# A change to a kernel

A Trainium2 kernel in Tile for eight cores. Each change is traced through the code before it is run; then its result is given, and at the end why.

## The inputs

From the reference program:

~~~python
kernel_name = 'mk_seq_preln_d1_jaxref_r4_b9e82a'
~~~

The reference program's inputs, by name, type and shape, before any split over the cores:

~~~text
L0_attn_qz: bfloat16 [4, 1024, 256]
L0_attn_ternary_factor_u: bfloat16 [1024, 256]
L0_attn_ternary_factor_v: bfloat16 [1024, 256]
L0_ffn_wq: bfloat16 [256, 256]
L0_ffn_wk: bfloat16 [256, 256]
L0_ffn_wv: bfloat16 [256, 256]
L0_ffn_wo: bfloat16 [256, 256]
L0_ffn_w1: bfloat16 [256, 1024]
L0_ffn_w2: bfloat16 [1024, 256]
L0_ffn_w3: bfloat16 [256, 1024]
L0_ffn_attn_norm_w: bfloat16 [256]
L0_ffn_ff_norm_w: bfloat16 [256]
L0_ffn_moe_norm_w: bfloat16 [256]
L0_ffn_router_w: bfloat16 [256, 8]
L0_ffn_ew1: bfloat16 [8, 256, 256]
L0_ffn_ew2: bfloat16 [8, 256, 256]
L0_ffn_ew3: bfloat16 [8, 256, 256]
~~~

## The kernel

This version passes the check below. Parts that the changes do not touch are left out, as marked.

~~~python
import ml_dtypes
import numpy as np
import concourse.bass as bass
from concourse import mybir
from concourse.replica_groups import get_cc_xor_peer_info
BF = mybir.dt.bfloat16
F32 = mybir.dt.float32
ACTF = mybir.ActivationFunctionType
OP = mybir.AluOpType
AX = mybir.AxisListType
EPS = 1e-5
NEG = -30000.0
SAFE = (75.0 / (0.25 * 256.0 * 1.03)) ** 2
def input_shard_spec():
    return {
        "L0_attn_qz": (("core_a", "core_b"), None, None),
        "L0_attn_ternary_factor_u": ("hbm", None),
        "L0_attn_ternary_factor_v": ("hbm", None),
    }
def _tables():
    kc = np.zeros((128, 1024), np.float32)
    qc = np.zeros((2, 128, 512), np.float32)
    for i in range(4):
        kc[32 * i + 16, :] = 1.0
        for j in range(4):
            kc[32 * i + 17 + j, 512 + 128 * j : 512 + 128 * (j + 1)] = 1.0
            qc[0, 32 * i + 17 + j, 128 * j : 128 * (j + 1)] = NEG
    mask = np.where(np.arange(128)[None, :] > np.arange(128)[:, None], NEG, 0.0)
    b16 = ml_dtypes.bfloat16
    return kc, qc.astype(b16), mask.astype(b16)
def kernel(tc, ins, outs):
# ... lines 32 to 43 left out
    with ExitStack() as es:
        sb = es.enter_context(tc.sbuf_pool(name="sb", bufs=1))
# ... lines 46 to 48 left out
        def psF():
            return ps.tile([128, 1024], F32, name="F", tag="F", bufs=3)
        def psT():
            return ps.tile([128, 8, 128], BF, name="T", tag="F", bufs=3)
        def psT_f32():
            return ps.tile([128, 512], F32, name="Tf", tag="F", bufs=3)
        def psA():
            return ps.tile([128, 512], F32, name="A", tag="A", bufs=1)
        def psB():
            return ps.tile([128, 512], F32, name="B", tag="B", bufs=1)
        half = nc.sync.partition_id() % 2
        xl = sb.tile([128, 8, 256], BF, name="xl")
        xv = x[0].rearrange("(j two p) d -> two p j d", two=2, p=128)
        uf = sb.tile([128, 4, 256], BF, name="uf")
        vf = sb.tile([128, 4, 256], BF, name="vf")
# ... lines 64 to 68 left out
        recv = sb.tile([128, 8, 256], BF, name="recv")
        gath = sb.tile([128, 7, 4, 256], BF, name="gath")
        ident = sb.tile([128, 128], BF, name="ident")
# ... lines 72 to 74 left out
        tri = sb.tile([128, 128], BF, name="tri")
# ... lines 76 to 78 left out
        mhalf = sb.tile([128, 4], F32, name="mhalf")
        nc.vector.memset(mhalf[:], -0.5)
        def rsqrt(o, i, scale, n):
            nc.gpsimd.tensor_scalar(o, i, scale, EPS, OP.mult, OP.add)
            nc.gpsimd.tensor_tensor(o, o, mhalf[:, 0:n], OP.pow)
        def ln_stats(src, mv):
            st = wk.tile([128, 6], F32, name="bn")
            nc.vector.bn_stats(out=st[:], in_=src)
            nc.vector.bn_aggr(out=mv, in_=st[:])
        def busy(n, out, lhsT, rhs):
            for _ in range(n):
                nc.tensor.matmul(out, lhsT=lhsT, rhs=rhs, start=True, stop=True)
        fTt = sb.tile([128, 2, 2, 512], BF, name="fTt", tag="r12")
        fT = {"u": fTt[:, 0, :, :], "v": fTt[:, 1, :, :]}
        z = sb.tile([128, 8, 256], BF, name="z", tag="r4")
        mv1 = sb.tile([128, 8, 2], F32, name="mv1")
        rs1 = sb.tile([128, 8], F32, name="rs1")
        nm1 = sb.tile([128, 8], F32, name="nm1")
        zT = sb.tile([128, 2, 1024], BF, name="zT", tag="r5")
        table = sb.tile([128, 1], F32, name="table")
        every = {mybir.EngineType.PE, mybir.EngineType.Activation, mybir.EngineType.DVE, mybir.EngineType.Pool}
        with tc.manual_schedule(engines=every):
# ... lines 101 to 117 left out
            for hh in range(2):
# ... lines 119 to 123 left out
                for i in range(4):
# ... lines 125 to 128 left out
                    else:
                        nc.vector.tensor_scalar(z[:, t, :], xl[:, t, :], mv1[:, t, 0:1], rs1[:, t : t + 1],
                                                OP.subtract, OP.mult)
                for i in range(4):
                    t = 4 * hh + i
# ... lines 134 to 138 left out
        def late(ins_):
            tc.add_manual_dep(ins_.ins, xd.ins.name,
                              mybir.DependencyInfo(mybir.DependencyClass.Sync, mybir.DependencyReason.DATA),
                              reason="weights after the tokens")
        def wload(name, k, n, t=None):
            if t is None:
                t = sb.tile([128, k, n], BF, name="w_" + name)
            late(nc.sync.dma_start(out=t[:, :, :], in_=ins["L0_ffn_" + name].rearrange("(k p) n -> p k n", p=128)))
            return t
        wqk = sb.tile([128, 2, 2, 256], BF, name="wqk", tag="r14")
# ... lines 149 to 152 left out
        kc = sb.tile([128, 512], BF, name="kc")
        late(nc.sync.dma_start(out=kc[:], in_=kc_d[:]))
        kb = sb.tile([128, 1], F32, name="kb")
        late(nc.sync.dma_start(out=kb[:], in_=kb_d[:]))
        qc = sb.tile([128, 512], BF, name="qc")
        late(nc.sync.dma_start(out=qc[:], in_=qc_d[bass.ds(half, 1)].rearrange("o p q -> (o p) q")))
        cmask = sb.tile([128, 128], BF, name="cmask")
        late(nc.sync.dma_start(out=cmask[:], in_=mk_d[:]))
        bones = sb.tile([128, 128], F32, name="bones")
        late(nc.sync.dma_start(out=bones[:], in_=bo_d[:]))
        identf = sb.tile([128, 128], F32, name="identf")
        late(nc.sync.dma_start(out=identf[:], in_=id_d[:]))
        wop = sb.tile([128, 4, 256], BF, name="wop")
        nc.gpsimd.memset(wop[:], 0.0)
        wo_v = ins["L0_ffn_wo"].rearrange("(g i d) n -> i d g n", g=4, i=4)
        for i in range(4):
            late(nc.sync.dma_start(out=wop[32 * i : 32 * i + 16, :, :], in_=wo_v[i]))
        nw = {}
        for nm in ("attn_norm_w", "ff_norm_w", "moe_norm_w"):
            t = sb.tile([128, 256], BF, name=nm)
            late(nc.sync.dma_start(out=t[:], in_=ins["L0_ffn_" + nm][:].partition_broadcast(128)))
            nw[nm] = t
        wqp = sb.tile([128, 2, 16, 32], BF, name="wqp")
        wkp = sb.tile([128, 2, 16, 32], BF, name="wkp")
        nc.gpsimd.memset(wqp[:], 0.0)
        nc.gpsimd.memset(wkp[:], 0.0)
        nc.gpsimd.tensor_copy(wqp[:, :, :, 0:16], wq_r.rearrange("p k (h d) -> p k h d", d=16))
        nc.gpsimd.tensor_copy(wkp[:, :, :, 0:16], wk_r.rearrange("p k (h d) -> p k h d", d=16))
        cnt = [0]
        def evict(o, i):
            cnt[0] += 1
            if cnt[0] % 2:
                nc.vector.tensor_copy(o, i)
            else:
                nc.scalar.copy(out=o, in_=i)
        UT = sb.tile([128, 4, 1024], BF, name="UT", tag="r1")
        VT = sb.tile([128, 4, 1024], BF, name="VT", tag="r2")
        Ut = sb.tile([128, 4, 8, 128], BF, name="Ut", tag="r3")
        Vt = sb.tile([128, 4, 8, 128], BF, name="Vt", tag="r9")
        def proj(dst, nm, hp, eng):
            F = psF()
            for n in range(2):
                for k in range(2):
                    nc.tensor.matmul(F[:, n * 512 : (n + 1) * 512], lhsT=fT[nm][:, k, hp * 128 : (hp + 1) * 128],
                                     rhs=zT[:, k, n * 512 : (n + 1) * 512], start=(k == 0), stop=(k == 1))
            if eng == "a":
                nc.scalar.copy(out=dst[:, hp, :], in_=F[:])
            else:
                nc.vector.tensor_copy(dst[:, hp, :], F[:])
        def projN(dst, nm, hp):
            F = psF()
            for t in range(8):
                for k in range(2):
                    nc.tensor.matmul(F[:, t * 128 : (t + 1) * 128], lhsT=zT[:, k, t * 128 : (t + 1) * 128],
                                     rhs=fT[nm][:, k, hp * 128 : (hp + 1) * 128], start=(k == 0), stop=(k == 1))
            nc.vector.tensor_copy(dst[:, hp, :, :].rearrange("p t r -> p (t r)"), F[:])
        def natT(dst, src, hp):
            nc.sync.dma_start_transpose(out=dst[:, hp, :, :], in_=src[:, hp, :])
        v1T = sb.tile([128, 4, 1024], BF, name="v1T", tag="r7")
        v2T = sb.tile([128, 4, 1024], BF, name="v2T", tag="r8")
        part1 = sb.tile([128, 1024], F32, name="part1", tag="r6")
        pairs = []
        for hp in range(4):
            for ti, th in enumerate((1, 0)):
                order = (0, 2, 4, 6) if ti == 0 else (4, 6, 0, 2)
                for pos, st in enumerate(order):
                    pairs.append((hp, th, st, ti, pos))
        live, sgT, acc, quad = {}, {}, {}, {}
        DIRECT = (6, 13, 20, 27, len(pairs) - 1)
        def do_F(p, j):
            hp, th, st, ti, pos = pairs[p]
            F = psF()
            for a in range(2):
                nc.tensor.matmul(F[:, a * 512 : (a + 1) * 512],
                                 lhsT=UT[a * 64 : (a + 1) * 64, hp, (st + j) * 128 : (st + j + 1) * 128],
                                 rhs=VT[a * 64 : (a + 1) * 64, hp, th * 512 : (th + 1) * 512],
                                 start=True, stop=True)
            if j == 0:
                if p % 2 == 0:
                    quad[0] = sb.tile([128, 2, 2, 2, 512], BF, name="sg", tag="e%d" % (p // 2 % 3))
# ... lines 233 to 235 left out
            if j == 1 and p not in DIRECT:
                t = wk.tile([128, 2, 2, 4, 128], BF, name="sgT", tag="sgT", bufs=5)
                nc.sync.dma_start_transpose(out=t[:].rearrange("p u a c s -> p (u a c) s"),
                                            in_=sg.rearrange("p u a t -> p (u a t)"))
                sgT[p] = lambda a, tt: t[:, :, a, tt, :]
        def do_FT(p, j):
            hp, th, st, ti, pos = pairs[p]
            F = psF()
            for c in range(2):
                tt = 2 * j + c
                for a in range(2):
                    nc.tensor.matmul(F[:, a * 512 + c * 256 : a * 512 + (c + 1) * 256],
                                     lhsT=VT[a * 64 : (a + 1) * 64, hp, (th * 4 + tt) * 128 : (th * 4 + tt + 1) * 128],
                                     rhs=UT[a * 64 : (a + 1) * 64, hp, st * 128 : (st + 2) * 128],
                                     start=True, stop=True)
            if j == 0:
                t = wk.tile([128, 2, 2, 512], BF, name="sgD", tag="sgT", bufs=5)
                sgT[p] = lambda a, tt: t[:, tt // 2, a, (tt % 2) * 256 : (tt % 2) * 256 + 256]
                sgT[p, 0] = t
            nc.scalar.activation(sgT[p, 0][:, j, :, :].rearrange("p a n -> p (a n)"), F[:], ACTF.Sigmoid,
                                 scale=1.0 / 1024.0)
        def do_v2(p):
            hp, th, st, ti, pos = pairs[p]
            if pos == 0:
                acc["v2"] = psA()
            A = acc["v2"]
            for j in range(2):
                for a in range(2):
                    nc.tensor.matmul(A[a * 64 : (a + 1) * 64, :], lhsT=Ut[:, hp, st + j, a * 64 : a * 64 + 64],
                                     rhs=live[p][:, j, a, :], start=(pos == 0 and j == 0), stop=(pos == 3 and j == 1))
            if pos == 3:
                nc.vector.tensor_copy(v2T[:, hp, th * 512 : (th + 1) * 512], A[:])
        def do_v1(p):
# ... lines 269 to 271 left out
            B = acc["v1"]
# ... lines 273 to 278 left out
            if pos % 2:
                c0 = (st // 4) * 512
                if ti == 0:
                    nc.vector.tensor_copy(part1[:, c0 : c0 + 512], B[:])
                else:
                    nc.vector.tensor_tensor(v1T[:, hp, c0 : c0 + 512], B[:], part1[:, c0 : c0 + 512], OP.add)
        Gs = sb.tile([128, 8, 256], BF, name="Gs", tag="r10")
        xg = sb.tile([128, 8, 256], F32, name="xg", tag="r11")
        xr = xg
        x2 = sb.tile([128, 8, 256], F32, name="x2", tag="r1")
        def do_G(t0):
            G = ps.tile([128, 2, 256], F32, name="G", tag="F", bufs=3)
# ... lines 291 to 298 left out
            nc.scalar.activation(Gs[:, sl, :], G[:], ACTF.Copy, scale=1.0 / 1024.0)
            dst, addend = (x2, xr) if t0 < 4 else (xg, xl)
            nc.vector.scalar_tensor_tensor(out=dst[:, sl, :], in0=G[:], scalar=1.0 / 1024.0, in1=addend[:, sl, :],
                                           op0=OP.mult, op1=OP.add)
        def send(src_q):
            for arm in tc.SwitchCoreId([mybir.EngineType.Pool]):
                pr = get_cc_xor_peer_info(arm.logical, 1, node_id_4=arm.node_id_4)
                cc.remote_dma(recv[:, 4 * (1 - src_q) : 4 * (1 - src_q) + 4, :], Gs[:, 4 * src_q : 4 * src_q + 4, :],
                              remote_sem=cc.sems[src_q], pid=pr.peer_pid, routing_id=pr.peer_routing_id,
                              dma_engine_mask=pr.peer_dma_mask)
        flag = sb.tile([128, 1], mybir.dt.int32, name="flag")
        gsum = sb.tile([128, 4], F32, name="gsum")
        gmx = sb.tile([128, 1], F32, name="gmx")
        def bound(st):
            if st < 2:
                for g in (2 * st, 2 * st + 1):
# ... lines 315 to 320 left out
                    gm = wk.tile([128, 128], F32, name="gm", tag="gm", bufs=2)
                    nc.vector.tensor_tensor(gm[:], gq[:, 0:128], bones[:], OP.mult)
                    nc.vector.tensor_tensor(gm[:], gm[:], gq[:, 128:256], OP.mult)
                    nc.vector.tensor_reduce(gsum[:, g : g + 1], gm[:], AX.X, OP.add)
            elif st == 2:
                gq = psT_f32()
                nc.tensor.matmul(gq[:, 0:4], lhsT=bones[:], rhs=gsum[:], start=True, stop=True)
                nc.vector.tensor_reduce(gmx[:], gq[:, 0:4], AX.X, OP.max)
            else:
                gq = psT_f32()
                nc.tensor.matmul(gq[0:1, 0:128], lhsT=gmx[:], rhs=identf[:], start=True, stop=True)
                nc.vector.tensor_reduce(gmx[0:1, :], gq[0:1, 0:128], AX.X, OP.max)
                nc.vector.tensor_scalar(gmx[0:1, :], gmx[0:1, :], SAFE, None, OP.is_le)
                nc.vector.tensor_scalar(flag[0:1, :], gmx[0:1, :], -1.0, 1.0, OP.mult, OP.add)
        LAG = 4
        NP = len(pairs)
        extra = {}
        for hp in range(1, 4):
            b0 = 8 * (hp - 1)
            extra[b0 + 2] = lambda hp=hp: proj(UT, "u", hp, "v")
            extra[b0 + 3] = lambda hp=hp: proj(VT, "v", hp, "v")
            if hp == 2:
                extra[b0 + 5] = lambda hp=hp: natT(Ut, UT, hp)
            else:
                extra[b0 + 5] = lambda hp=hp: projN(Ut, "u", hp)
            extra[b0 + 6] = lambda hp=hp: natT(Vt, VT, hp)
        for st, p in enumerate((25, 26, 27, 28)):
            extra[p] = lambda st=st: bound(st)
        with tc.manual_schedule(engines={mybir.EngineType.PE, mybir.EngineType.SP}):
            proj(UT, "u", 0, "v")
            proj(VT, "v", 0, "a")
            for p in range(NP + LAG):
# ... lines 353 to 366 left out
                if p == NP - 1:
                    warm = sb.tile([128, 1], BF, name="warm")
# ... lines 369 to 375 left out
                if p == NP - 2 + LAG:
                    do_G(6)
        ew = {}
        for n, nm in enumerate(("ew1", "ew3", "ew2")):
            t = sb.tile([128, 8, 2, 256], BF, name=nm, tag="e%d" % n)
            for e4 in range(2):
                nc.sync.dma_start(out=t[:, 4 * e4 : 4 * e4 + 4], in_=ins["L0_ffn_" + nm][4 * e4 : 4 * e4 + 4].rearrange(
                    "e (k p) n -> p e k n", p=128))
            ew[nm] = t
        w1 = wload("w1", 2, 1024)
        w3 = wload("w3", 2, 1024)
# ... lines 387 to 389 left out
        )
        unsafe = nc.values_load(flag[0:1, 0:1], engines=[mybir.EngineType.PE, mybir.EngineType.DVE],
                                min_val=0, max_val=1)
        send(1)
        cc.wait_inc(cc.sems[1], 16, acquire=[recv[:, 0:4, :]])
        z2 = sb.tile([128, 8, 256], BF, name="z2", tag="r4")
        z2f = sb.tile([128, 4, 256], F32, name="z2f", tag="r6")
        z2l = sb.tile([128, 4, 256], BF, name="z2l", tag="r13")
        mv2 = sb.tile([128, 8, 2], F32, name="mv2")
        rs2 = sb.tile([128, 8], F32, name="rs2")
        nm2 = sb.tile([128, 8], F32, name="nm2")
        xz = sb.tile([128, 4, 256], F32, name="xz", tag="r7")
        def ln2_stats(t0):
            sl = slice(t0, t0 + 2)
            for t in (t0, t0 + 1):
                ln_stats(x2[:, t, :], mv2[:, t, :])
            rsqrt(rs2[:, sl], mv2[:, sl, 1], 1.0, 2)
        def ln2_x(t0):
            sl = slice(t0, t0 + 2)
            nc.vector.tensor_tensor(x2[:, sl, :], xg[:, sl, :], recv[:, sl, :], OP.add)
        def ln2_z(t0, act):
            sl = slice(t0, t0 + 2)
            if act:
                nc.vector.scalar_tensor_tensor(out=nm2[:, sl], in0=mv2[:, sl, 0], scalar=-1.0, in1=rs2[:, sl],
                                               op0=OP.mult, op1=OP.mult)
            for t in (t0, t0 + 1):
                if act:
                    nc.scalar.activation(z2[:, t, :], x2[:, t, :], ACTF.Identity, bias=nm2[:, t : t + 1],
                                         scale=rs2[:, t : t + 1])
                else:
                    nc.vector.tensor_scalar(z2[:, t, :], x2[:, t, :], mv2[:, t, 0:1], rs2[:, t : t + 1],
                                            OP.subtract, OP.mult)
        every = {mybir.EngineType.PE, mybir.EngineType.DVE, mybir.EngineType.Activation, mybir.EngineType.Pool}
        with tc.manual_schedule(engines=every):
            for i in range(2):
                nc.vector.tensor_tensor(xr[:, 2 * i : 2 * i + 2, :], xl[:, 2 * i : 2 * i + 2, :],
                                        recv[:, 2 * i : 2 * i + 2, :], OP.add)
            do_G(0)
            ln2_stats(0)
            do_G(2)
        send(0)
        cc.wait_inc(cc.sems[0], 16, acquire=[recv[:, 4:8, :]])
        ps_ctx.__exit__(None, None, None)
        ps = es.enter_context(tc.psum_pool(name="ps2", bufs=1, reuse_waits="tile"))
        def psS():
            return ps.tile([128, 2, 512], F32, name="S", tag="S", bufs=2)
        hn = [0]
        def tagH():
            hn[0] += 1
            return "H%d" % (hn[0] % 2)
        def psH(tag=None):
            return ps.tile([128, 512], F32, name="H", tag=tag or tagH(), bufs=1)
        def psT():
            return ps.tile([128, 8, 128], BF, name="T", tag=tagH(), bufs=1)
        def psA():
            return ps.tile([128, 512], F32, name="A", tag="A", bufs=1)
        def psB():
            return ps.tile([128, 512], F32, name="B", tag="B", bufs=1)
        z2T = sb.tile([128, 2, 1024], BF, name="z2T", tag="r5")
        z2lT = sb.tile([128, 2, 512], BF, name="z2lT", tag="r14")
        KT = sb.tile([128, 4, 1024], BF, name="KT", tag="r2")
        QT = sb.tile([128, 4, 512], BF, name="QT", tag="r12")
        vp = sb.tile([128, 8, 16, 32], BF, name="vp", tag="r9")
        nc.gpsimd.memset(vp[:], 1.0)
        def ln2_T(t0, eng):
            tp = psT()
            for i in range(2):
                for k in range(2):
                    nc.tensor.transpose(tp[:, 2 * k + i, :], z2[:, t0 + i, k * 128 : (k + 1) * 128], ident[:])
            o, i_ = z2T[:, :, t0 * 128 : (t0 + 2) * 128], tp[:, 0:4, :].rearrange("p (k i) s -> p k (i s)", k=2)
            if eng:
                nc.scalar.copy(out=o, in_=i_)
            else:
                nc.vector.tensor_copy(o, i_)
        def ln2_f(t0):
            sl = slice(t0, t0 + 2)
            nc.vector.scalar_tensor_tensor(out=nm2[:, sl], in0=mv2[:, sl, 0], scalar=-1.0, in1=rs2[:, sl],
                                           op0=OP.mult, op1=OP.mult)
            for t in (t0, t0 + 1):
                nc.scalar.activation(z2f[:, t, :], x2[:, t, :], ACTF.Identity, bias=nm2[:, t : t + 1],
                                     scale=rs2[:, t : t + 1])
        def ln2_low(t0):
            for t in (t0, t0 + 1):
                nc.gpsimd.tensor_tensor(z2l[:, t, :], z2f[:, t, :], z2[:, t, :], OP.subtract)
        def ln2_xz():
            for t in range(4):
                nc.gpsimd.tensor_tensor(xz[:, t, :], x2[:, t, :], z2f[:, t, :], OP.add)
        def heads(wt, hh, g2, put):
            F = psS()
            for n in range(2):
                g = 2 * g2 + n
                for k in range(2):
                    nc.tensor.matmul(F[:, n, :], lhsT=wt[:, k, 4 * g : 4 * g + 4, :].rearrange("p h d -> p (h d)"),
                                     rhs=z2T[:, k, hh * 512 : (hh + 1) * 512], start=(k == 0), stop=(k == 1))
            put(slice(2 * g2, 2 * g2 + 2), F)
        def put_q(gs, F):
            nc.vector.tensor_tensor(QT[:, gs, :], F[:], qc[:].unsqueeze(1).to_broadcast([128, 2, 512]), OP.add)
        def put_k0(gs, F):
            nc.scalar.activation(KT[:, gs, 0:512], F[:], ACTF.Identity, bias=kb[:])
        def put_k1(gs, F):
            nc.vector.tensor_tensor(KT[:, gs, 512:1024], F[:], kc[:].unsqueeze(1).to_broadcast([128, 2, 512]), OP.add)
        def vproj(t0):
            F = psS()
            for i in range(4):
                for k in range(2):
                    nc.tensor.matmul(F[:, i // 2, (i % 2) * 256 : (i % 2) * 256 + 256],
                                     lhsT=z2T[:, k, (t0 + i) * 128 : (t0 + i + 1) * 128],
                                     rhs=wv[:, k, :], start=(k == 0), stop=(k == 1))
            nc.scalar.copy(out=vp[:, t0 : t0 + 4, :, 0:16], in_=F[:].rearrange("p b (i h d) -> p (b i) h d", i=2, d=16))
        def lowT():
            tp = psT()
            for k in range(2):
                for i in range(4):
                    nc.tensor.transpose(tp[:, 4 * k + i, :], z2l[:, i, k * 128 : (k + 1) * 128], ident[:])
            nc.vector.tensor_copy(z2lT[:], tp[:].rearrange("p (k i) s -> p k (i s)", k=2))
        gbc = sb.tile([128, 8, 512], BF, name="gbc", tag="r8")
        gateb = sb.tile([128, 4, 8], BF, name="gateb")
        def router():
            lg = psH()
            for i in range(4):
                n = 0
# ... lines 511 to 516 left out
            lmax = sb.tile([128, 4], F32, name="lmax")
            nc.vector.tensor_reduce(lmax[:], lgv, AX.X, OP.max)
            ev = sb.tile([128, 4, 8], F32, name="ev")
            nc.vector.tensor_tensor(ev[:], lgv, lmax[:].unsqueeze(2).to_broadcast([128, 4, 8]), OP.subtract)
            nc.scalar.activation(ev[:], ev[:], ACTF.Exp)
            esum = sb.tile([128, 4], F32, name="esum")
            nc.vector.tensor_reduce(esum[:], ev[:], AX.X, OP.add)
            nc.vector.reciprocal(esum[:], esum[:])
            top = sb.tile([128, 4, 8], F32, name="top")
            rep = sb.tile([128, 4, 8], F32, name="rep")
# ... lines 527 to 531 left out
            gate = sb.tile([128, 4, 8], F32, name="gate")
            nc.vector.tensor_tensor(gate[:], ev[:], rep[:], OP.subtract)
            nc.vector.tensor_tensor(gateb[:], gate[:], esum[:].unsqueeze(2).to_broadcast([128, 4, 8]), OP.mult)
        def gates():
            for q in range(4):
                gp = psS()
                for u in range(2):
                    e = 2 * q + u
                    for i in range(4):
                        nc.tensor.matmul(gp[:, u, i * 128 : (i + 1) * 128],
                                         lhsT=gateb[:, i, e : e + 1].to_broadcast([128, 128]),
                                         rhs=ident[:], start=True, stop=True)
                if q % 2:
                    nc.vector.tensor_scalar(gbc[:, 2 * q : 2 * q + 2, :], gp[:], 0.5, None, OP.mult)
                else:
                    nc.scalar.activation(gbc[:, 2 * q : 2 * q + 2, :], gp[:], ACTF.Copy, scale=0.5)
        def row_maxima():
            mx = wk.tile([128, 4, 16], F32, name="mx", tag="mx", bufs=1)
            mpad = wk.tile([128, 16, 32], BF, name="mpad", tag="mpad", bufs=1)
            nc.vector.memset(mpad[:], 0.0)
            for j in range(4):
                n = (j + 1) * 128
                for g in range(4):
                    keys = KT[:, g, :].rearrange("p (w k) -> p w k", w=2)
                    F = [psS() for _ in range(2 if j < 2 else 4)]
                    for i in range(4):
                        rows = slice(32 * i, 32 * i + 32)
                        q = QT[rows, g, j * 128 : n]
                        if j < 2:
                            nc.tensor.matmul(F[i // 2][:, i % 2, 0 : 2 * n].rearrange("p (w k) -> p w k", w=2), lhsT=q,
                                             rhs=keys[rows, :, 0:n], start=True, stop=True, tile_position=(32 * i, 0))
                        else:
                            for w in range(2):
                                nc.tensor.matmul(F[i][:, w, 0:n], lhsT=q, rhs=keys[rows, w, 0:n],
                                                 start=True, stop=True, tile_position=(32 * i, 0))
                        if j < 2 and i % 2:
                            v = F[i // 2][:, :, j * 128 : n]
                            nc.vector.tensor_tensor(v, v, cmask[:].unsqueeze(1).to_broadcast([128, 2, 128]), OP.add)
                            nc.vector.tensor_reduce(mx[:, j, 4 * g + i - 1 : 4 * g + i + 1], F[i // 2][:, :, 0 : 2 * n],
                                                    AX.X, OP.max)
                        elif j >= 2:
                            v = F[i][:, 0, j * 128 : n]
                            nc.vector.tensor_tensor(v, v, cmask[:], OP.add)
                            nc.vector.tensor_reduce(mx[:, j, 4 * g + i : 4 * g + i + 1], F[i][:, :, 0:n], AX.XY, OP.max)
                nc.vector.tensor_scalar(mpad[:, :, 16], mx[:, j, :], -1.0, None, OP.mult)
                tp = psT()
                for g in range(4):
                    nc.tensor.transpose(tp[:, g, :], mpad[:, 4 * g : 4 * g + 4, :].rearrange("p h d -> p (h d)"), ident[:])
                nc.vector.tensor_tensor(QT[:, :, j * 128 : (j + 1) * 128], QT[:, :, j * 128 : (j + 1) * 128],
                                        tp[:, 0:4, :], OP.add)
        oT = sb.tile([128, 4, 512], BF, name="oT", tag="r10")
        pvs, Ps = {}, {}
        def att_S(st, pairwise=False):
            F = [psS() for _ in range(2)]
            rows = ((0, 1), (2, 3)) if pairwise else ((0, 1, 2, 3),)
            for w, (g, j, q0, n, off, _, _), i4 in (
                [(w, b, i4) for i4 in rows for w in range(2) for b in st]
            ):
                if True:
                    kt = 4 * w + j
                    for i in i4:
                        nc.tensor.matmul(F[i // 2][:, i % 2, w * 256 + off : w * 256 + off + n],
                                         lhsT=KT[32 * i : 32 * i + 32, g, kt * 128 : (kt + 1) * 128],
                                         rhs=QT[32 * i : 32 * i + 32, g, q0 : q0 + n],
                                         start=True, stop=True, tile_position=(32 * i, 0))
            P = wk.tile([128, 4, 2, 256], BF, name="P", tag="sgT", bufs=5)
            for i in range(2):
                nc.scalar.activation(P[:, 2 * i : 2 * i + 2, :, :].rearrange("p i w n -> p (i w n)"),
                                     F[i][:].rearrange("p i n -> p (i n)"), ACTF.Exp, scale=0.25)
            Ps[st] = P
        def att_mask(st):
            P = Ps[st]
            offs = [off for g, j, q0, n, off, _, _ in st if q0 == 128 * j]
            if len(offs) == 2:
                v = P[:, :, 0, :].rearrange("p i (o n) -> p i o n", o=2)
                nc.vector.tensor_tensor(v, v, tri[:].unsqueeze(1).unsqueeze(1).to_broadcast([128, 4, 2, 128]), OP.min)
            elif offs:
                v = P[:, :, 0, offs[0] : offs[0] + 128]
                nc.vector.tensor_tensor(v, v, tri[:].unsqueeze(1).to_broadcast([128, 4, 128]), OP.min)
        def att_PV(st):
            P = Ps.pop(st)
            for g, j, q0, n, off, acc, col in st:
                new = acc not in pvs
                if new:
                    pvs[acc] = psB() if acc == "0b" else psA()
                for w in (1, 0):
                    kt = 4 * w + j
                    for i in range(4):
                        nc.tensor.matmul(pvs[acc][32 * i : 32 * i + 32, col : col + n], lhsT=vp[:, kt, 4 * g + i, :],
                                         rhs=P[:, i, w, off : off + n], start=(new and w == 1), stop=True,
                                         tile_position=(0, 32 * i), skip_group_check=True)
        pTs = {}
        def norm_a(acc, width):
            pT = wk.tile([128, 16, 32], F32, name="pT", tag="pT", bufs=2)
            nc.vector.transpose(pT[:, 0 : width // 32, :].rearrange("p c r -> p (c r)"), pvs[acc][:, 0:width])
            pTs[acc] = pT
        def norm_b(acc, parts):
            n = parts[-1][2] + parts[-1][3]
            pT = pTs.pop(acc)[:, 0 : n // 32, :]
            rc = wk.tile([128, 16], F32, name="rc", tag="rc", bufs=2)
            nc.vector.reciprocal(rc[:, 0 : n // 32], pT[:, :, 16])
            oN = wk.tile([128, 16, 32], BF, name="oN", tag="oN", bufs=2)
            nc.vector.tensor_tensor(oN[:, 0 : n // 32, :], pT,
                                    rc[:, 0 : n // 32].unsqueeze(2).to_broadcast([128, n // 32, 32]), OP.mult)
            oNf = oN[:].rearrange("p c r -> p (c r)")
            for g, q0, c, w in parts:
                nc.vector.transpose(oT[:, g, q0 : q0 + w], oNf[:, c : c + w])
        def rms_scale(src, pre=1.0):
            junk = wk.tile([128, 256], BF, name="junk", tag="junk", bufs=2)
            ss = wk.tile([128, 1], F32, name="ss", tag="ss", bufs=4)
            nc.scalar.activation(junk[:], src, ACTF.Square, scale=pre, accum_out=ss[:])
            rs = wk.tile([128, 1], F32, name="rs", tag="rs", bufs=4)
            rsqrt(rs[:], ss[:], 1.0 / 256.0, 1)
            return rs
        def mm_glu(H, wt, rhs, nm):
            n = 512 // nm
            for m in range(nm):
                for k in range(2):
                    nc.tensor.matmul(H[:, m * n : (m + 1) * n], lhsT=wt(k, m), rhs=rhs(k), start=(k == 0), stop=(k == 1))
        def glu_a(H, wa, rhs, nm):
            mm_glu(H, wa, rhs, nm)
            n = 512 // nm
            th_ = wk.tile([128, nm, n], BF, name="th_", tag="th_", bufs=2)
            nc.scalar.activation(th_[:].rearrange("p m n -> p (m n)"), H, ACTF.Tanh, scale=0.5)
            am = wk.tile([128, nm, n], BF, name="am", tag="am", bufs=2)
            nc.vector.scalar_tensor_tensor(out=am[:], in0=th_[:], scalar=1.0,
                                           in1=H.rearrange("p (m n) -> p m n", m=nm), op0=OP.add, op1=OP.mult)
            return am
        def glu_b(H, wb, rhs, dst, nm, am, staged=False):
            mm_glu(H, wb, rhs, nm)
            if staged:
                h3 = wk.tile([128, 512], BF, name="h3", tag="h3", bufs=2)
                nc.scalar.copy(out=h3[:], in_=H)
                H = h3[:]
            nc.vector.tensor_tensor(dst, am[:], H.rearrange("p (m n) -> p m n", m=nm), OP.mult)
        base = sb.tile([128, 4, 256], F32, name="base", tag="r11")
        hb = sb.tile([128, 4, 256], BF, name="hb", tag="r13")
        hT = sb.tile([128, 2, 512], BF, name="hT", tag="r14")
        fg = sb.tile([128, 8, 512], BF, name="fg", tag="r3")
        ob = sb.tile([128, 4, 256], BF, name="ob")
        ams, g2s, mos, mss = {}, {}, {}, {}
        def exp_a(hf, e):
            q0 = 256 * hf
            ams[hf, e] = glu_a(psH("H0")[:], lambda k, m: ew["ew1"][:, e, k, m * 128 : (m + 1) * 128],
                               lambda k: z2T[:, k, q0 : q0 + 256], 2)
        def exp_b(hf, e):
            q0 = 256 * hf
            gg = wk.tile([128, 2, 256], BF, name="gg", tag="gg", bufs=3)
            glu_b(psH("H1")[:], lambda k, m: ew["ew3"][:, e, k, m * 128 : (m + 1) * 128],
                  lambda k: z2T[:, k, q0 : q0 + 256], gg[:], 2, ams.pop((hf, e)))
            g2 = wk.tile([128, 2, 256], BF, name="g2", tag="g2", bufs=3)
            nc.gpsimd.tensor_tensor(g2[:], gg[:], gbc[:, e : e + 1, q0 : q0 + 256].to_broadcast([128, 2, 256]), OP.mult)
            g2s[hf, e] = g2
        def exp_O(hf, e):
            if e == 0:
                mos[0] = psB()
            mo, g2 = mos[0], g2s.pop((hf, e))
            for m in range(2):
                for i in range(2):
                    nc.tensor.matmul(mo[:, i * 256 : (i + 1) * 256], lhsT=g2[:, m, i * 128 : (i + 1) * 128],
                                     rhs=ew["ew2"][:, e, m, :], start=(e == 0 and m == 0 and i == 0),
                                     stop=(e == 7 and m == 1), skip_group_check=True)
        def moe_copy(hf):
            ms = wk.tile([128, 2, 256], F32, name="ms", tag="ms", bufs=1)
            nc.vector.tensor_copy(ms[:].rearrange("p i n -> p (i n)"), mos[0][:])
            mss[hf] = ms
        def moe_ss(hf):
            mss[hf, "rs"] = [rms_scale(mss[hf][:, i, :]) for i in range(2)]
        def moe_out(hf):
            for i in range(2):
                t = 2 * hf + i
                nc.vector.scalar_tensor_tensor(out=base[:, t, :], in0=mss[hf][:, i, :], scalar=mss[hf, "rs"][i][:],
                                               in1=nw["moe_norm_w"][:], op0=OP.mult, op1=OP.mult)
                nc.gpsimd.tensor_tensor(base[:, t, :], base[:, t, :], xz[:, t, :], OP.add)
        def dense_a(t):
            ao = psH()[:, 0:256]
            for g in range(4):
                nc.tensor.matmul(ao, lhsT=oT[:, g, t * 128 : (t + 1) * 128], rhs=wop[:, g, :],
                                 start=(g == 0), stop=(g == 3))
            rs = rms_scale(ao)
            tm = wk.tile([128, 256], F32, name="tm", tag="tm", bufs=2)
            nc.vector.tensor_tensor(tm[:], ao, nw["attn_norm_w"][:], OP.mult)
            nc.vector.scalar_tensor_tensor(out=hb[:, t, :], in0=tm[:], scalar=rs[:], in1=z2f[:, t, :],
                                           op0=OP.mult, op1=OP.add)
            nc.vector.scalar_tensor_tensor(out=base[:, t, :], in0=tm[:], scalar=rs[:], in1=base[:, t, :],
                                           op0=OP.mult, op1=OP.add)
        def dense_t(t):
            tp = psT()
            for k in range(2):
                nc.tensor.transpose(tp[:, k, :], hb[:, t, k * 128 : (k + 1) * 128], ident[:])
            nc.scalar.copy(out=hT[:, :, t * 128 : (t + 1) * 128], in_=tp[:, 0:2, :])
        def dense_h(t, u, wide=False):
            c0 = 4 * u * 128
            H = psS() if wide else None
            H = (H[:, 0, :], H[:, 1, :]) if wide else (psH("H0")[:], psH("H1")[:])
            am = glu_a(H[0], lambda k, m: w1[:, k, c0 + m * 128 : c0 + (m + 1) * 128],
                       lambda k: hT[:, k, t * 128 : (t + 1) * 128], 4)
            glu_b(H[1], lambda k, m: w3[:, k, c0 + m * 128 : c0 + (m + 1) * 128],
                  lambda k: hT[:, k, t * 128 : (t + 1) * 128], fg[:, 4 * u : 4 * u + 4, t * 128 : (t + 1) * 128], 4, am, t < 2)
        def dense_o(t):
            fo = psH()[:, 0:256]
            for m in range(8):
                nc.tensor.matmul(fo, lhsT=fg[:, m, t * 128 : (t + 1) * 128], rhs=w2[:, m, :],
                                 start=(m == 0), stop=(m == 7))
            rs = rms_scale(fo, 0.5)
            tm = wk.tile([128, 256], F32, name="tm", tag="tm", bufs=2)
            nc.vector.tensor_tensor(tm[:], fo, ffh[:], OP.mult)
            nc.vector.scalar_tensor_tensor(out=ob[:, t, :], in0=tm[:], scalar=rs[:], in1=base[:, t, :],
                                           op0=OP.mult, op1=OP.add)
        ffh = sb.tile([128, 256], F32, name="ffh")
        nc.gpsimd.tensor_scalar(ffh[:], nw["ff_norm_w"][:], 0.5, None, OP.mult)
        ov = out.rearrange("b (j two p) d -> b two p j d", two=2, p=128)
        def gather(hf, a, b, q):
            sl = slice(2 * hf + a, 2 * hf + b)
            sem = cc.sems[2 + q]
            for arm in tc.SwitchCoreId([mybir.EngineType.Pool]):
                r = arm.logical % 8
                if r:
                    pr = get_cc_xor_peer_info(arm.logical, r, node_id_4=arm.node_id_4)
                    cc.remote_dma(gath[:, r - 1, sl, :], ob[:, sl, :], remote_sem=sem, pid=pr.peer_pid,
                                  routing_id=pr.peer_routing_id, dma_engine_mask=pr.peer_dma_mask)
                else:
                    n = sum(get_cc_xor_peer_info(arm.logical, q, node_id_4=arm.node_id_4).peer_dma_mask.bit_count()
                            for q in range(1, 8))
                    cc.wait_inc(sem, n, acquire=[gath[:, :, sl, :]])
        ex = [(hf, e) for hf in (1, 0) for e in range(8)]
        every = {mybir.EngineType.PE, mybir.EngineType.DVE, mybir.EngineType.Activation, mybir.EngineType.Pool}
        with tc.manual_schedule(engines=every):
            Fw = psS()
            busy(14, Fw[:, 0, :], ident[:], wv[:].rearrange("p k n -> p (k n)"))
            ln2_z(0, False)
            ln2_T(0, True)
            ln2_f(0)
            ln2_stats(2)
            ln2_x(4)
            ln2_z(2, False)
            ln2_T(2, True)
            ln2_f(2)
            ln2_low(0)
# ... lines 771 to 774 left out
            ln2_xz()
            ln2_z(4, True)
            heads(wqp, 0, 0, put_q)
            heads(wkp, 0, 0, put_k0)
            ln2_z(6, True)
            lowT()
            heads(wqp, 0, 1, put_q)
# ... lines 782 to 789 left out
        with tc.If(unsafe):
            row_maxima()
        steps, ends = [], {}
        for gp in range(2):
            for u in range(2):
                for j in range(3):
                    steps.append(((2 * gp + u, j, 256, 256, 0, "3%d" % gp, 256 * u),))
            steps.append(tuple((2 * gp + u, 3, 384, 128, 128 * u, "3%d" % gp, 256 * u + 128) for u in range(2)))
            ends[len(steps) - 1] = ("3%d" % gp, 512, [(2 * gp + u, 256, 256 * u, 256) for u in range(2)])
        for g in range(4):
            steps.append(tuple((g, j, 128, 128, 128 * j, "1", 128 * g) for j in range(2)))
        ends[len(steps) - 1] = ("1", 512, [(g, 128, 128 * g, 128) for g in range(4)])
        for gp in range(2):
            acc = "0" + "ab"[gp]
            steps.append(tuple((2 * gp + u, 0, 0, 128, 128 * u, acc, 128 * u) for u in range(2)))
            ends[len(steps) - 1] = (acc, 256, [(2 * gp + u, 0, 128 * u, 128) for u in range(2)])
        NS = len(steps)
        mid = {n: [] for n in range(NS + 1)}
        post = {n: [] for n in range(NS + 1)}
        for u in range(16):
            mid[u + 2].append(lambda u=u: exp_O(*ex[u]))
        for hf, u in ((1, 7), (0, 15)):
            post[u + 2].append(lambda hf=hf: moe_copy(hf))
            post[u + 3].append(lambda hf=hf: moe_ss(hf))
            post[u + 4].append(lambda hf=hf: moe_out(hf))
        mid[16] += [lambda: dense_a(2), lambda: dense_a(3)]
        mid[17] += [lambda: dense_t(2), lambda: dense_t(3), lambda: dense_h(2, 0)]
        mid[18] += [lambda: dense_h(2, 1), lambda: dense_h(3, 0)]
        mid[19] += [lambda: dense_h(3, 1), lambda: dense_o(2)]
        pe = {mybir.EngineType.PE}
        nb = [None]
        def att(rng):
            for n in rng:
                if n < 16:
                    exp_a(*ex[n])
                if nb[0]:
                    norm_b(nb[0][0], nb[0][2])
                    nb[0] = None
                if n < NS:
                    att_S(steps[n], n >= 16)
                for f in mid[n]:
                    f()
                if n:
                    att_PV(steps[n - 1])
                if n < 16:
                    exp_b(*ex[n])
                if n - 1 in ends:
                    nb[0] = ends[n - 1]
                    norm_a(nb[0][0], nb[0][1])
                if n < NS:
                    att_mask(steps[n])
                for f in post[n]:
                    f()
        gates()
        att(range(NS + 1))
        if True:
            norm_b(nb[0][0], nb[0][2])
            dense_a(1)
            dense_o(3)
            dense_a(0)
            dense_t(1)
            dense_h(1, 0)
        gather(1, 0, 2, 0)
        if True:
            dense_h(1, 1, True)
            dense_t(0)
            dense_h(0, 0)
            dense_h(0, 1, True)
            dense_o(1)
        gather(0, 1, 2, 1)
        if True:
            dense_o(0)
        gather(0, 0, 1, 2)
        is0 = nc.sync.partition_id() == 0
        with tc.If(is0):
            for sl in (slice(2, 4), slice(1, 2), slice(0, 1)):
                nc.sync.dma_start(out=ov[0, 0][:, sl, :], in_=ob[:, sl, :])
                for r in range(1, 8):
                    nc.sync.dma_start(out=ov[r // 2, r % 2][:, sl, :], in_=gath[:, r - 1, sl, :])
~~~

## The check

Each version is built for the chip and then run in the instruction-level simulator with its race detector on. The run must end, and the outputs must be finite and agree with the reference within bounds. A version can fail by a data race, a semaphore race, a deadlock, NaN or inf, wrong values, a read of memory that it has not written, or a refusal by the build. The simulator fills memory that was never written with NaN and refuses most reads of bytes that still belong to an earlier tile. Tile gives a tile its slot at its first write; tiles of one tag take their slots in the order in which the code first writes them, while other ready work may be reordered; a deadlock over slots is found when the kernel is built. The race detector takes semaphore waits and drains, with what follows from them, as order. Queue order serves between TensorE's matmuls and transposes, except in the row-tile case below; on another engine it does not order a compute instruction's write after an earlier compute instruction's read, whatever the distance. It also counts as data races, when nothing orders them, two engines on one PSUM bank and 32-partition quadrant, reads included; two matmuls from different row tiles of one tiling mode into one bank and quadrant; and two Pool instructions in which different Q7 cores both read or both write the same 16 partitions, the cores being counted from each operand's start partition. A wait on an engine's compute instruction covers its earlier compute instructions. Most reads of SBUF or PSUM bytes last written under another tensor's name are refused, padding included.

## Change 1, to the kernel above

~~~diff
--- before.py
+++ after.py
@@ -664,24 +664,27 @@
                 nc.scalar.copy(out=h3[:], in_=H)
                 H = h3[:]
             nc.vector.tensor_tensor(dst, am[:], H.rearrange("p (m n) -> p m n", m=nm), OP.mult)
-        base = sb.tile([128, 4, 256], F32, name="base", tag="r11")
         hb = sb.tile([128, 4, 256], BF, name="hb", tag="r13")
         hT = sb.tile([128, 2, 512], BF, name="hT", tag="r14")
         fg = sb.tile([128, 8, 512], BF, name="fg", tag="r3")
         ob = sb.tile([128, 4, 256], BF, name="ob")
         ams, g2s, mos, mss = {}, {}, {}, {}
-        def exp_a(hf, e):
+        def exp_a(hf, e, H=None):
             q0 = 256 * hf
-            ams[hf, e] = glu_a(psH("H0")[:], lambda k, m: ew["ew1"][:, e, k, m * 128 : (m + 1) * 128],
+            ams[hf, e] = glu_a(psH("H0")[:] if H is None else H, lambda k, m: ew["ew1"][:, e, k, m * 128 : (m + 1) * 128],
                                lambda k: z2T[:, k, q0 : q0 + 256], 2)
-        def exp_b(hf, e):
+        def exp_b(hf, e, H=None):
             q0 = 256 * hf
             gg = wk.tile([128, 2, 256], BF, name="gg", tag="gg", bufs=3)
-            glu_b(psH("H1")[:], lambda k, m: ew["ew3"][:, e, k, m * 128 : (m + 1) * 128],
+            glu_b(psH("H1")[:] if H is None else H, lambda k, m: ew["ew3"][:, e, k, m * 128 : (m + 1) * 128],
                   lambda k: z2T[:, k, q0 : q0 + 256], gg[:], 2, ams.pop((hf, e)))
             g2 = wk.tile([128, 2, 256], BF, name="g2", tag="g2", bufs=3)
             nc.gpsimd.tensor_tensor(g2[:], gg[:], gbc[:, e : e + 1, q0 : q0 + 256].to_broadcast([128, 2, 256]), OP.mult)
             g2s[hf, e] = g2
+        def exp_wide(hf, e):
+            H = psS()
+            exp_a(hf, e, H[:, 0, :])
+            exp_b(hf, e, H[:, 1, :])
         def exp_O(hf, e):
             if e == 0:
                 mos[0] = psB()
@@ -697,12 +700,13 @@
             mss[hf] = ms
         def moe_ss(hf):
             mss[hf, "rs"] = [rms_scale(mss[hf][:, i, :]) for i in range(2)]
+            for i in range(2):
+                nc.gpsimd.tensor_tensor(mss[hf][:, i, :], mss[hf][:, i, :], nw["moe_norm_w"][:], OP.mult)
         def moe_out(hf):
             for i in range(2):
                 t = 2 * hf + i
-                nc.vector.scalar_tensor_tensor(out=base[:, t, :], in0=mss[hf][:, i, :], scalar=mss[hf, "rs"][i][:],
-                                               in1=nw["moe_norm_w"][:], op0=OP.mult, op1=OP.mult)
-                nc.gpsimd.tensor_tensor(base[:, t, :], base[:, t, :], xz[:, t, :], OP.add)
+                nc.vector.scalar_tensor_tensor(out=xz[:, t, :], in0=mss[hf][:, i, :], scalar=mss[hf, "rs"][i][:],
+                                               in1=xz[:, t, :], op0=OP.mult, op1=OP.add)
         def dense_a(t):
             ao = psH()[:, 0:256]
             for g in range(4):
@@ -713,7 +717,7 @@
             nc.vector.tensor_tensor(tm[:], ao, nw["attn_norm_w"][:], OP.mult)
             nc.vector.scalar_tensor_tensor(out=hb[:, t, :], in0=tm[:], scalar=rs[:], in1=z2f[:, t, :],
                                            op0=OP.mult, op1=OP.add)
-            nc.vector.scalar_tensor_tensor(out=base[:, t, :], in0=tm[:], scalar=rs[:], in1=base[:, t, :],
+            nc.vector.scalar_tensor_tensor(out=xz[:, t, :], in0=tm[:], scalar=rs[:], in1=xz[:, t, :],
                                            op0=OP.mult, op1=OP.add)
         def dense_t(t):
             tp = psT()
@@ -736,7 +740,7 @@
             rs = rms_scale(fo, 0.5)
             tm = wk.tile([128, 256], F32, name="tm", tag="tm", bufs=2)
             nc.vector.tensor_tensor(tm[:], fo, ffh[:], OP.mult)
-            nc.vector.scalar_tensor_tensor(out=ob[:, t, :], in0=tm[:], scalar=rs[:], in1=base[:, t, :],
+            nc.vector.scalar_tensor_tensor(out=ob[:, t, :], in0=tm[:], scalar=rs[:], in1=xz[:, t, :],
                                            op0=OP.mult, op1=OP.add)
         ffh = sb.tile([128, 256], F32, name="ffh")
         nc.gpsimd.tensor_scalar(ffh[:], nw["ff_norm_w"][:], 0.5, None, OP.mult)
@@ -804,62 +808,48 @@
             steps.append(tuple((2 * gp + u, 0, 0, 128, 128 * u, acc, 128 * u) for u in range(2)))
             ends[len(steps) - 1] = (acc, 256, [(2 * gp + u, 0, 128 * u, 128) for u in range(2)])
         NS = len(steps)
-        mid = {n: [] for n in range(NS + 1)}
-        post = {n: [] for n in range(NS + 1)}
-        for u in range(16):
-            mid[u + 2].append(lambda u=u: exp_O(*ex[u]))
-        for hf, u in ((1, 7), (0, 15)):
-            post[u + 2].append(lambda hf=hf: moe_copy(hf))
-            post[u + 3].append(lambda hf=hf: moe_ss(hf))
-            post[u + 4].append(lambda hf=hf: moe_out(hf))
-        mid[16] += [lambda: dense_a(2), lambda: dense_a(3)]
-        mid[17] += [lambda: dense_t(2), lambda: dense_t(3), lambda: dense_h(2, 0)]
-        mid[18] += [lambda: dense_h(2, 1), lambda: dense_h(3, 0)]
-        mid[19] += [lambda: dense_h(3, 1), lambda: dense_o(2)]
-        pe = {mybir.EngineType.PE}
+        units = {0: 0, 1: 1, 2: 2, 3: 3, 4: 4, 5: 5, 6: 6, 7: 7, 8: 8, 9: 9, 10: 10, 11: 11, 12: 12, 13: 13, 14: 14, 15: 15}
+        mid = {2: 'O0', 3: 'O1', 4: 'O2', 5: 'O3', 6: 'O4', 7: 'O5', 8: 'O6', 9: 'O7 C1', 10: 'Q1 O8', 11: 'M1 O9', 12: 'O10', 13: 'O11', 14: 'O12', 15: 'O13', 16: 'O14', 17: 'O15 C0 A2 A3', 18: 'Q0 T2 T3 H2,0', 19: 'M0 H2,1 H3,0', 20: 'H3,1 D2'}
+        tail = 'N A1 D3 A0 T1 H1,0 g2,4,0 W1,1 T0 H0,0 W0,1 D1 g1,2,1 D0 g0,1,2'
+        calls = {
+            "A": lambda t: dense_a(t),
+            "T": lambda t: dense_t(t),
+            "H": lambda t, u: dense_h(t, u),
+            "W": lambda t, u: dense_h(t, u, True),
+            "D": lambda t: dense_o(t),
+            "O": lambda e: exp_O(*ex[e]),
+            "U": lambda e: exp_wide(*ex[e]),
+            "V": lambda e: (exp_a(*ex[e]), exp_b(*ex[e])),
+            "C": lambda hf: moe_copy(hf),
+            "Q": lambda hf: moe_ss(hf),
+            "M": lambda hf: moe_out(hf),
+            "N": lambda: norm_b(nb[0][0], nb[0][2]),
+            "g": lambda a, b, q: gather(a // 2, a % 2, b - a + a % 2, q),
+        }
         nb = [None]
-        def att(rng):
-            for n in rng:
-                if n < 16:
-                    exp_a(*ex[n])
-                if nb[0]:
-                    norm_b(nb[0][0], nb[0][2])
-                    nb[0] = None
-                if n < NS:
-                    att_S(steps[n], n >= 16)
-                for f in mid[n]:
-                    f()
-                if n:
-                    att_PV(steps[n - 1])
-                if n < 16:
-                    exp_b(*ex[n])
-                if n - 1 in ends:
-                    nb[0] = ends[n - 1]
-                    norm_a(nb[0][0], nb[0][1])
-                if n < NS:
-                    att_mask(steps[n])
-                for f in post[n]:
-                    f()
+        def do(plan):
+            for w in plan.split():
+                calls[w[0]](*[int(v) for v in w[1:].split(",") if v])
         gates()
-        att(range(NS + 1))
-        if True:
-            norm_b(nb[0][0], nb[0][2])
-            dense_a(1)
-            dense_o(3)
-            dense_a(0)
-            dense_t(1)
-            dense_h(1, 0)
-        gather(1, 0, 2, 0)
-        if True:
-            dense_h(1, 1, True)
-            dense_t(0)
-            dense_h(0, 0)
-            dense_h(0, 1, True)
-            dense_o(1)
-        gather(0, 1, 2, 1)
-        if True:
-            dense_o(0)
-        gather(0, 0, 1, 2)
+        for n in range(NS + 1):
+            if n in units:
+                exp_a(*ex[units[n]])
+            if nb[0]:
+                do("N")
+                nb[0] = None
+            if n < NS:
+                att_S(steps[n], n >= 16)
+            do(mid.get(n, ""))
+            if n:
+                att_PV(steps[n - 1])
+            if n in units:
+                exp_b(*ex[units[n]])
+            if n - 1 in ends:
+                nb[0] = ends[n - 1]
+                norm_a(nb[0][0], nb[0][1])
+            if n < NS:
+                att_mask(steps[n])
+        do(tail)
         is0 = nc.sync.partition_id() == 0
         with tc.If(is0):
             for sl in (slice(2, 4), slice(1, 2), slice(0, 1)):
~~~

### Trace

1. The diff, hunk by hunk.
 - `base` ([128,4,256] F32, tag r11) is removed.
 - `exp_a` and `exp_b` gain an optional `H`; a new `exp_wide` uses a `psS()` tile.
 - `moe_ss` gains two Pool multiplies, in place on `ms`, by `nw["moe_norm_w"]`.
 - `moe_out` becomes one DVE op, in place on `xz` (F32, tag r7).
 - `dense_a` accumulates into `xz`; `dense_o` reads `xz`.
 - The `mid`/`post` lists and `att` become strings run by `do`; `C`, `Q` and `M` move from `post` into `mid` at the same trips, and the dense work moves to other trips; the tail and the gathers come from `tail`.

2. Removal of `base`. Does anything still name it? Its users were `moe_out`, `dense_a` and `dense_o`, and all three now name `xz`. Tag r11 still holds `xg`: 8·256·4 = 8 KiB against 4 KiB for `base`, so the slot's size is unchanged and space does not grow.

3. `exp_a(hf, e, H=None)`. The loop calls `exp_a(*ex[units[n]])`, so `H` is None and `psH("H0")[:]` or `psH("H1")[:]` is used as before. No plan string contains a `U` or `V` word, so `exp_wide` never runs and takes no `S` slot.

4. Who writes `xz` before its first read? `ln2_xz()` runs `nc.gpsimd.tensor_tensor(xz[:, t, :], x2[:, t, :], z2f[:, t, :], OP.add)` for t = 0..3, called in the manual schedule ahead of all attention trips. All four tiles carry the name `xz`. `v1T`, the earlier holder of r7, has its last use in the earlier `do_G` work (partly left out); `xz` already took the slot there.

5. Sum per tile. Before: base = ms·rs·w + xz, then + tm·rs. Now: xz + (ms·w)·rs and xz + tm·rs, in either order. Does the order matter? For t = 2, 3, M1 (trip 11) precedes A2 and A3 (trip 17). For t = 0, 1, M0 (trip 19) precedes A1 and A0 in the tail. Additions commute up to F32 rounding, and here the order is even the old one. `dense_a` takes its residual for `hb` from `z2f`, not `xz`, so `hb` does not see the MoE sum. Values agree.

6. `ms` in place: does the statistic see the scaled data? `moe_ss` first traces two `rms_scale` calls, where ACT Square reads `mss[hf][:, i, :]`, and only then the Pool multiplies. Tile tracks the write after read. Moreover, the Pool `rsqrt` calls ahead of them read `ss`, written by those same ACT instructions. `moe_out` on DVE reads the product after Pool's write, a tracked dependency between engines. RMS is taken of the unscaled `ms`, as before.

7. Legality of the new operands. The Pool multiply takes F32 and BF16 SBUF inputs and an F32 SBUF output; `ln2_low` already mixes F32 and BF16 on Pool. No PSUM operand is involved, which the Trainium skill's PSUM page forbids to Pool. All operands start at partition 0, so each Q7 core keeps to its own 16 partitions; the two multiplies touch different columns i = 0 and 1. The DVE op reads `ms` and `xz` at partition 0, one start quadrant, with a [128,1] F32 scalar.

8. Same-engine order on `xz`. M1 writes tiles 2 and 3 on DVE, A2/A3 read and rewrite them on DVE, and D2/D3 read them. The Trainium skill's VectorE page warns that DRAIN does not make a same-engine read-after-write safe. These are tile accesses outside any critical section, so Tile records each pair and emits the semaphore; the old `base` chain from `dense_a` to `dense_o` was likewise a pair of DVE ops under that tracking. No reader of old `xz` remains to be overtaken.

9. Parser. "N" gives `"".split(",")` = [""], filtered to no arguments. "H2,0" gives dense_h(2, 0). "g2,4,0" gives gather(1, 0, 4−2+0 = 2, 0), slice(2,4), semaphore 2. "g1,2,1" gives gather(0, 1, 2−1+1 = 2, 1), slice(1,2), semaphore 3. "g0,1,2" gives gather(0, 0, 1, 2), slice(0,1), semaphore 4. The three calls and their waits match the removed ones. `nb` is bound after `calls` but before any call, and the lambda looks it up late.

10. Trips. Steps: two blocks of 7 (0–6, 7–13), four (14–17), two (18, 19), so NS = 20 and n runs 0..20; `ends` has 6, 13, 17, 18, 19.
 - n = 0: exp_a(unit 0), att_S(0), no mid, exp_b. n = 2: O0 reads `g2` of trip 0 before exp_b(2) makes a third, within bufs=3.
 - n = 9: O7 stops the accumulation, then C1 copies `mos[0]`. n = 10: Q1, then O8 has e = 0 and takes a new `psB()`. Can O8 overwrite the sum before C1? C1 is earlier in code and reads the old tile, so slot B waits for it.
 - n = 11: M1 uses the two `rs` tiles from Q1.
 - n = 17: O15, C0. Is `ms` (bufs=1) free? M1 at trip 11 was its last reader. A2 and A3 need `oT` columns 256..511: ends[13] gets norm_a at 14 and N at 15.
 - n = 18: Q0, T2, T3, H2,0. n = 19: M0, H2,1, H3,0; no `rms_scale` lies between Q0 and M0, so at most two held `rs` of four.
 - n = 20: N for "0a", H3,1, D2, then PV(19) takes psB for "0b". C0 at 17 released B.

11. Tail. N finishes "0b". A1 needs ends[17], normalised at 19. D3 follows H3,0 and H3,1. A0 follows N. g2,4,0 follows D2 and D3. W1,1 precedes D1; H0,0 and W0,1 precede D0; each gather follows its `ob` writes. M0 at 19 precedes D1 and D0.

12. Could slots deadlock under the moved order? Among the tiles allocated anew from call to call, those held across calls are P (5), g2 (3), am (2), pT (2), rs (4), ms (1), A and B. `am` is held only from exp_a to exp_b at n < 16, where no dense_h stands between. B was followed above; the users of A, `att_PV` and `norm_a`, keep their trips. Every H and S tile is consumed by its own call before the next tile of its tag, so code order is itself a feasible schedule.

13. Left-out parts (in `bound`, `do_F`, `do_G`, `do_v1`, `router` and elsewhere) are untouched and decide nothing here. The riskiest new access is the Pool write into `ms` after ACT's Square; the order in `moe_ss`, with `rms_scale` reading first and Tile tracking the pair, closes it. Next is `xz` as accumulator, closed by `ln2_xz()`. No fault was found; the forecast is a pass.

Verdict before the run: it passes the check (chance of passing: 90 in 100).

### Result

The version passed the check.

## Why change 1 passed

A near version deadlocked:

~~~text
concourse.bass_interp.DeadlockException: Deadlock detected!
Tile B_3944 (needed by I-3945, InstMatmult from kernel.py::620) is waiting for a slot of tag 'B' (without tag= or offset=, a tile's tag is its name) of pool 'ps2' (bufs=1); all of that tag's slots are held by B_3475.
Tile H_4043 (needed by I-4045, InstMatmult from kernel.py::650) is waiting for a slot of tag 'H0' of pool 'ps2' (bufs=1); all of that tag's slots are held by H_4024.
Tile H_4088 (needed by I-4101, InstMatmult from kernel.py::650) is waiting for a slot of tag 'H1' of pool 'ps2' (bufs=1); all of that tag's slots are held by H_4044.
[cut]
~~~

From that version to this one:

~~~diff
--- before.py
+++ after.py
@@ -809,7 +809,7 @@
             ends[len(steps) - 1] = (acc, 256, [(2 * gp + u, 0, 128 * u, 128) for u in range(2)])
         NS = len(steps)
-        units = {0: 0, 1: 1, 2: 2, 3: 3, 4: 4, 6: 5, 7: 6, 8: 7, 9: 8, 10: 9, 12: 10, 13: 11, 15: 12, 16: 13}
-        mid = {2: 'O0', 3: 'O1', 4: 'O2', 5: 'O3', 6: 'O4', 8: 'O5', 9: 'O6', 10: 'O7', 11: 'O8 C1', 12: 'O9 Q1', 13: 'M1', 14: 'O10', 15: 'O11', 16: 'A2', 17: 'O12 A3', 18: 'O13 T2 T3'}
-        tail = 'N A1 U14 H2,0 A0 T1 H2,1 U15 T0 H3,0 H3,1 H1,0 O14 D2 W1,1 O15 C0 Q0 D3 M0 g2,4,0 H0,0 W0,1 D1 g1,2,1 D0 g0,1,2'
+        units = {0: 0, 1: 1, 2: 2, 3: 3, 4: 4, 5: 5, 6: 6, 7: 7, 8: 8, 9: 9, 10: 10, 11: 11, 12: 12, 13: 13, 14: 14, 15: 15}
+        mid = {2: 'O0', 3: 'O1', 4: 'O2', 5: 'O3', 6: 'O4', 7: 'O5', 8: 'O6', 9: 'O7 C1', 10: 'Q1 O8', 11: 'M1 O9', 12: 'O10', 13: 'O11', 14: 'O12', 15: 'O13', 16: 'O14', 17: 'O15 C0 A2 A3', 18: 'Q0 T2 T3 H2,0', 19: 'M0 H2,1 H3,0', 20: 'H3,1 D2'}
+        tail = 'N A1 D3 A0 T1 H1,0 g2,4,0 W1,1 T0 H0,0 W0,1 D1 g1,2,1 D0 g0,1,2'
         calls = {
             "A": lambda t: dense_a(t),
~~~

The fragile point is tag `B` in pool `ps2`, `bufs=1`. Two users share it: the MoE accumulator, `mos[0] = psB()` at `e == 0`, and the attention accumulator "0b", whose `psB()` comes in `att_PV` of the last step, at trip 20.

Here `17: 'O15 C0 A2 A3'` ends the second accumulation and copies it out three trips before that PV, so the slot is free. The earlier handover also holds: `9: 'O7 C1'` comes before O8 at trip 10.

In the near version O8 takes `B` at trip 11, while `O14`, `O15` and `C0` stand in `tail`, after trip 20. Its message fits: B_3944, needed by an att_PV matmul, waits for a slot held by B_3475, which by the plan is the O8 accumulator. That slot is freed only by `C0`, which needs O15 and so U15.

Likely the cycle closes because N needs the blocked PV and A0 needs N, so A0 keeps its H tile, and H2,1, placed before U15, waits in tag `H0` (the first H line of the message; the second is a `dense_h` tile placed after U15; both are needed by `mm_glu` matmuls). U15 takes its PSUM from tag `S`, but its `th_` and `am` tiles come after those of the blocked H2,1 in code order, so it would wait too. The message does not name those calls.

The near version has a second fault that the message does not show: `11: 'O8 C1'` rebinds `mos[0]` before C1, so C1 would copy the wrong accumulator. The rule, from the message and the check's text: a one-slot tag is granted in code order and held until its tile's last use.

The new `xz` and `ms` accesses hold by tracked order: Squares first in `moe_ss`, `ln2_xz()` before the trips.

On a chip. No chip run of this version is shown, and a pass in the simulator leaves that open.

The trace in hindsight. The forecast was right. Step 10 decided it: C0 at 17 releases B before PV(19) at trip 20. Recounted: NS = 20, `ends` at 6, 13, 17, 18, 19, and "0b" belongs to step 19.

One clause of step 12 is too broad: `att_S` writes both of its S tiles before either Exp reads one, so an S tile is not always consumed before the next of its tag. Tag `S` has two slots, so the conclusion stands. Step 12 also leans on how the builder grants slots, which the message of the near version supports. Step 13 ranks the Pool write into `ms` as riskiest; the near run shows the `B` handover to be the tighter place, though step 10 had closed it.

The pass settles for the checker the doubts over `ms` in place, `xz` as accumulator and the gather words. Left-out lines carried only the remark in step 4 on the last use of `v1T`, which the change does not touch.

To carry over. When a schedule plan moves work between trips, list for each `bufs=1` tag its tiles in code order and check that each tile's last reader, with all that this reader needs, comes before the next tile's first write.
